# A change to a kernel

A Trainium2 kernel in raw Bass. Each change is traced through the code before it is run; then its result is given, and at the end why.

## The inputs

The reference program's inputs, by name, type and shape:

~~~text
L0_attn_x: float32 [8, 1024, 256]
L0_attn_ln_w: float32 [2, 256]
L0_attn_ln_b: float32 [2, 256]
L0_attn_in_proj_w: float32 [2, 1160, 256]
L0_attn_conv_w: float32 [2, 640, 4]
L0_attn_conv_b: float32 [2, 640]
L0_attn_dt_bias: float32 [2, 8]
L0_attn_A_log: float32 [2, 8]
L0_attn_D: float32 [2, 8]
L0_attn_rms_w: float32 [2, 512]
L0_attn_out_proj_w: float32 [2, 256, 512]
L0_ffn_qweights: int32 [6, 256, 256]
L0_ffn_scales: float32 [6, 256, 16]
L0_ffn_biases: float32 [6, 256]
L0_ffn_lora_a: float32 [6, 32, 256]
L0_ffn_lora_b: float32 [6, 256, 32]
L0_ffn_ln_gamma: float32 [3, 256]
L0_ffn_ln_beta: float32 [3, 256]
~~~

## The kernel

This version passes the check below. Parts that the changes do not touch are left out, as marked.

~~~python
from contextlib import ExitStack
import numpy as np
import concourse.bass as bass
from concourse import mybir
F32 = mybir.dt.float32
F32R = mybir.dt.float32r
BF16 = mybir.dt.bfloat16
I32 = mybir.dt.int32
ALU = mybir.AluOpType
ACT = mybir.ActivationFunctionType
P = 128
DM = 256
KD = DM // P
DI = 512
T = DI // P
NH = 8
HD = 64
# ... lines 18 to 21 left out
CHUNKS = LEN // P
NB = 4
GROUPS = SEQ // NB
ITEMS = CHUNKS * GROUPS
W = NB * P
HALO = TAPS - 1
EPS = 1e-5
QCONV = T + 1
PARTS = 3
ROWS = 64
BLOCKS = 3
RANK = 32
UNITS = 4
SLOTS = ITEMS * BLOCKS
# ... lines 36 to 38 left out
C_SEL = C_MASK + NH * P
# ... lines 40 to 43 left out
def constants():
# ... lines 45 to 49 left out
    for half in range(2):
        for dup in range(2):
            for part in range(PARTS):
                for h in range(NH):
                    row = ROWS * half + PARTS * NH * dup + NH * part + h
                    c[row, C_MASK + h * P:C_MASK + (h + 1) * P] = -1 if dup else 1
                    if not dup:
                        odd = h % 2
                        at = C_SEL + P * odd + HD * odd
                        c[row, at:at + HD] = 1
# ... lines 60 to 68 left out
def over_items(eng, step):
    for layer in range(LAYERS):
        for p in range(2):
            step(ITEMS * layer + p, layer, 0, p)
        with eng.Fori(0, CHUNKS - 2) as i:
            for p in range(2):
                step(2 * i + (ITEMS * layer + 2 + p), layer, i + 1, p)
        for p in range(2):
            step(ITEMS * layer + ITEMS - 2 + p, layer, CHUNKS - 1, p)
def follows(n, by):
    return not isinstance(n, int) or n + by < LAYERS * ITEMS
def layer_of(n, layer, by):
    return (n + by) // ITEMS if isinstance(n, int) else layer
def follows_any(n):
    return not isinstance(n, int) or n > 0
def starts_layer(n):
    return isinstance(n, int) and n % ITEMS == 0 and n < LAYERS * ITEMS
def ends_sequence(n):
    return isinstance(n, int) and n % ITEMS >= ITEMS - GROUPS
MOMENTS = ("sum2", "gap", "within", "gap2", "spread", "mean")
def moments(nc, dve, tiles, stats, mom, var, s_stats, s_mom, s_var, n, sign=1, ready=lambda b: None, factor=1.0, eps=EPS):
    for b in range(NB):
        ready(b)
        nc.vector.bn_stats(stats[:, b, :], tiles[b]).then_inc(s_stats, 1)
    combine(nc, dve, stats, mom, var, s_stats, s_mom, s_var, n, sign, factor, eps)
def combine(nc, dve, stats, mom, var, s_stats, s_mom, s_var, n, sign=1, factor=1.0, eps=EPS):
    at = {name: mom[:, i, :] for i, name in enumerate(MOMENTS)}
    dve.wait_ge(s_stats, NB * n + NB)
    nc.vector.tensor_tensor(at["gap"], stats[:, :, 1], stats[:, :, 4], ALU.subtract).then_inc(s_mom, 1)
    nc.vector.tensor_tensor(at["within"], stats[:, :, 2], stats[:, :, 5], ALU.add).then_inc(s_mom, 1)
    nc.vector.tensor_tensor(at["sum2"], stats[:, :, 1], stats[:, :, 4], ALU.add).then_inc(s_mom, 1)
    dve.wait_ge(s_mom, 6 * n + 1)
    nc.vector.tensor_tensor(at["gap2"], at["gap"], at["gap"], ALU.mult).then_inc(s_mom, 1)
    dve.wait_ge(s_mom, 6 * n + 4)
    nc.vector.scalar_tensor_tensor(at["spread"], at["gap2"], DM / 4.0, at["within"], ALU.mult, ALU.add).then_inc(s_mom, 1)
    nc.vector.tensor_scalar(at["mean"], at["sum2"], 0.5 * sign, None, ALU.mult).then_inc(s_mom, 1)
    dve.wait_ge(s_mom, 6 * n + 5)
    nc.vector.tensor_scalar(var, at["spread"], factor / DM, eps, ALU.mult, ALU.add).then_inc(s_var, 1)
# ... lines 107 to 111 left out
def mamba_layers(nc, x, h, out, w):
    with ExitStack() as ctx:
        def sb(name, shape, dt=F32):
            return ctx.enter_context(nc.sbuf_tensor(f"L_{name}", shape, dt))
        def bank(name):
            return ctx.enter_context(nc.psum_tensor(f"L_{name}", [P, 512], F32))
        def sem(name):
            return nc.alloc_semaphore(name=f"L_{name}")
# ... lines 120 to 126 left out
        def vector(layer, name, i=0, n=None):
            return vec[:, layer, V_AT[name] + i:V_AT[name] + (VECTORS[name] if n is None else i + n)]
# ... lines 129 to 136 left out
        hin = [sb(f"hin{p}", [P, NB, DM]) for p in range(2)]
        hres = [sb(f"hres{p}", [P, NB, DM]) for p in range(2)]
        var0, mean0, rstd0 = sb("var0", [P, NB]), [sb(f"mean0_{p}", [P, NB]) for p in range(2)], [sb(f"rstd0_{p}", [P, NB]) for p in range(2)]
        stats, mom, var, rstd, shift = sb("stats", [P, NB, 6]), sb("mom", [P, 6, NB]), sb("var", [P, NB]), sb("rstd", [P, NB]), sb("shift", [P, NB])
# ... lines 141 to 172 left out
        BIAS_AT = NB
        h_in = [sem(f"h_in{p}") for p in range(2)]
# ... lines 175 to 209 left out
        def _(sp):
            def load_in(n, layer, c, p):
                wait(sp, u_turned, KD * (n - 1))
                if layer > 0 and isinstance(n, int) and n < ITEMS + GROUPS + 1:
                    sp.wait_ge(stored, 16 * (n - ITEMS + 1))
                sp.dma_start(hin[p][:, :, :], item_tokens(src[layer], c, p)).then_inc(h_in[p], 16)
# ... lines 216 to 222 left out
            def step(n, layer, c, p):
# ... lines 224 to 229 left out
                if isinstance(n, int) and n == ITEMS:
                    sp.wait_ge(stored, 16 * ITEMS)
# ... lines 232 to 242 left out
            store(LAYERS * ITEMS - 1, LAYERS - 1, CHUNKS - 1, 1)
            sp.wait_ge(stored, 16 * LAYERS * ITEMS)
        @block.tensor
        def _(pe):
            def turn_u(n, p):
                pe.wait_ge(ln_done, n + 1)
                wait(pe, z_done, T * n)
                for kd in range(KD):
                    for b in range(NB):
                        last = nc.tensor.transpose(front[kd][:, b * P:(b + 1) * P], hin[p][:, b, kd * P:(kd + 1) * P], ident[:, :])
                    last.then_inc(u_turned, 1)
            def fold_bias(layer):
# ... lines 255 to 257 left out
                else:
                    pe.wait_ge(ss_done, ITEMS * layer - 1)
# ... lines 260 to 264 left out
                at = BIAS_AT + 2 * T + 1
                for kd in range(KD):
                    last = nc.tensor.matmul(ybank[1][:, at:at + NH], lnb_rows[:, kd, :], raw[:, kd, NPROJ - NH:NPROJ],
                                            start=kd == 0, stop=kd == KD - 1)
                last.then_inc(bias_summed, 1)
            def project_dt(n):
                if starts_layer(n):
                    pe.wait_ge(lo_ready, KD * (n // ITEMS + 1))
# ... lines 273 to 501 left out
            result(LAYERS * ITEMS - 1, LAYERS - 1, 1)
        @block.scalar
        def _(act):
            def norm(n, p):
                act.wait_ge(ln_shift, n + 1)
                for b in range(NB):
                    last = nc.scalar.activation(hin[p][:, b, :], hin[p][:, b, :], ACT.Identity, bias=shift[:, b:b + 1], scale=rstd[:, b:b + 1])
                last.then_inc(ln_done, 1)
            def round_u(n):
                for kd in range(KD):
# ... lines 512 to 514 left out
                    nc.scalar.activation(uhi[:, kd, :], front[kd][:, :], ACT.Copy).then_inc(u_hi, 1)
            def keep_dt(n):
# ... lines 517 to 520 left out
                nc.scalar.activation(dtT[0:NH, :], front[0][0:NH, :], ACT.Copy).then_inc(dt_kept, 1)
# ... lines 522 to 538 left out
            def keep_halo(n, g):
                act.wait_ge(x_raw, QCONV * n + QCONV)
                act.wait_ge(halo_set, n + 1)
                if isinstance(n, int) and n >= ITEMS and n % ITEMS < GROUPS:
                    act.wait_ge(halo_cleared, (n // ITEMS - 1) * GROUPS + g + 1)
                nc.scalar.activation(halo[g][:, :, :, :].rearrange("p q b i -> p (q b) i"),
                                     xpad[:, :, :, P:P + HALO].rearrange("p q b i -> p (q b) i"), ACT.Copy).then_inc(halo_kept, 1)
# ... lines 546 to 572 left out
            def keep_b(n):
                act.wait_ge(bt_turned, n + 1)
                wait(act, st_ready, 2 * n)
                nc.scalar.activation(bt[:, :, :], mix[1][:, :].rearrange("p (b c) -> p b c", b=NB)[:, :, 0:NS], ACT.Copy).then_inc(bt_done, 1)
# ... lines 577 to 582 left out
            def fold_weights(layer):
                act.wait_ge(raw_in, 16 * (layer + 1))
                wait(act, proj, N_PROJ * ITEMS * layer)
                for kd in range(KD):
                    nc.scalar.activation(whi[:, kd, :], raw[:, kd, :], ACT.Copy, scale=vector(layer, "ln_w", kd, 1)).then_inc(hi_ready, 1)
# ... lines 588 to 671 left out
        def _(pool):
# ... lines 673 to 675 left out
            def model_norm(n, p):
                wait(pool, res_normed, 2 * (n - 1))
                rsqrt(rstd0[p], var0, ln0_var, 2 * n + 1, ln0_rstd)
            def layer_norm(n):
                wait(pool, ln_done, n)
                rsqrt(rstd, var, ln_var, n, ln_rstd)
                pool.wait_ge(ln_rstd, n + 1)
                pool.wait_ge(ln_mom, 6 * n + 6)
                nc.gpsimd.tensor_tensor(shift[:, :], mom[:, 5, :], rstd[:, :], ALU.mult).then_inc(ln_shift, 1)
            def second_operands(n):
                pool.wait_ge(dops, 2 * n + 2)
                wait(pool, ec_ready, NB * n)
                nc.gpsimd.tensor_tensor(dmov[:, 1, :, :], dmovT[:, 1, :].unsqueeze(1).broadcast_to([P, NH, P]), mask[:, :, :],
                                        ALU.mult).then_inc(dmov2_done, 1)
            def add_squares(n, t):
                pool.wait_ge(y_sq, T * n + t + 1)
                wait(pool, sq_added, (T - 1) * n + t - 1)
                nc.gpsimd.tensor_tensor(sq[:, 0, :], sq[:, 0, :], sq[:, t, :], ALU.add).then_inc(sq_added, 1)
            def norm_residual(n, c, p):
# ... lines 695 to 699 left out
                nc.gpsimd.tensor_tensor(hres[p][:, :, :], hres[p][:, :, :], rstd0[p][:, :].unsqueeze(2).broadcast_to([P, NB, DM]),
                                        ALU.mult).then_inc(res_normed, 1)
            def gate(n, t):
                pool.wait_ge(y_skip, T * n + t + 1)
                pool.wait_ge(z_done, T * n + T)
                nc.gpsimd.tensor_tensor(yg[:, t, :], yg[:, t, :], sz[:, t, :], ALU.mult).then_inc(y_gated, 1)
            def first_tap(n, layer, p, i):
# ... lines 707 to 711 left out
                nc.gpsimd.tensor_tensor(xc[p][:, q, :].rearrange("p (b i) -> p b i", b=NB), xpad[:, q, :, 0:P],
                                        vector(layer, "conv_w", q * TAPS, 1).unsqueeze(2).broadcast_to([P, NB, P]), ALU.mult).then_inc(tap0, 1)
            def to_end(n, p, b):
# ... lines 715 to 718 left out
                nc.gpsimd.tensor_tensor(wx[:, b, :, :], dtx[:, b, :, :], decay[p][:, b, :].unsqueeze(2).broadcast_to([P, NH, HD]),
                                        ALU.mult).then_inc(wx_done, 1)
            def decay_state(n, p):
# ... lines 722 to 725 left out
                nc.gpsimd.tensor_tensor(sdec[:, :, :, :], state[p][:, :, :, :], sdecay[p][:, :, :].unsqueeze(3).broadcast_to([P, NB, T, HD]),
                                        ALU.mult).then_inc(sdec_done, 1)
# ... lines 728 to 778 left out
        def _(dve):
            def layer_moments(n, layer, c, p):
                dve.wait_ge(h_in[p], 16 * (CHUNKS * layer + c + 1))
                wait(dve, ln_shift, n)
                twice = dict(factor=1.0 + EPS, eps=EPS * EPS) if layer == 0 else {}
                moments(nc, dve, [hin[p][:, b, :] for b in range(NB)], stats, mom, var[:, :], ln_stats, ln_mom, ln_var, n, sign=-1, **twice)
                if layer == 0:
                    wait(dve, ln0_rstd, n)
                    wait(dve, res_normed, 2 * (n - 1))
                    nc.vector.tensor_scalar(mean0[p][:, :], mom[:, 0, :], 0.5, None, ALU.mult).then_inc(ln0_var, 1)
                    nc.vector.tensor_scalar(var0[:, :], mom[:, 4, :], 1.0 / DM, EPS, ALU.mult, ALU.add).then_inc(ln0_var, 1)
            def fold_rows(layer):
                dve.wait_ge(vec_in, 16)
                wait(dve, bias_summed, layer)
                for kd in range(KD):
                    nc.vector.tensor_scalar(lnb_rows[:, kd, :], ones[:, :], vector(layer, "ln_b", kd, 1), None, ALU.mult).then_inc(rows_ready, 1)
            def fold_weights(layer):
                for kd in range(KD):
                    dve.wait_ge(hi_ready, KD * layer + kd + 1)
                    nc.vector.scalar_tensor_tensor(wlo[:, kd, :], raw[:, kd, :], vector(layer, "ln_w", kd, 1), whi[:, kd, :].bitcast(F32),
                                                   ALU.mult, ALU.subtract).then_inc(lo_ready, 1)
            def keep_bias(layer):
# ... lines 801 to 803 left out
                nc.vector.tensor_tensor(cbias[:, layer, :], ybank[1][:, BIAS_AT + T:BIAS_AT + 2 * T + 1], now, ALU.mult).then_inc(cbias_scaled, 1)
                dve.wait_ge(cbias_scaled, layer + 1)
                nc.vector.tensor_tensor(cbias[:, layer, :], cbias[:, layer, :], vector(layer, "conv_b"), ALU.add)
                at = BIAS_AT + 2 * T + 1
                nc.vector.tensor_tensor(dtb[:, layer, :], ybank[1][:, at:at + NH], vector(layer, "dt_bias"), ALU.add).then_inc(bias_ready, 1)
            def fold_outputs(layer):
                dve.wait_ge(wo_in, 16 * LAYERS)
                for t in range(T):
                    last = nc.vector.tensor_scalar(wo[layer][:, t, :], wo[layer][:, t, :], vector(layer, "rms_w", t, 1), None, ALU.mult)
# ... lines 813 to 821 left out
            def bias_dt(n, layer):
# ... lines 823 to 825 left out
                nc.vector.tensor_tensor(dtraw[:, :, :], front[0][:, :].rearrange("p (b h) -> p b h", b=NB)[:, :, 0:NH],
                                        dtb[:, layer, :].unsqueeze(1).broadcast_to([P, NB, NH]), ALU.add).then_inc(dt_biased, 1)
            def finish_dt(n, layer, p):
                dve.wait_ge(dt_ln, n + 1)
                nc.vector.scalar_tensor_tensor(dtv[p][:, :, :], dtraw[:, :, :], 0.0, dtln[:, :, :], ALU.max, ALU.add).then_inc(dt_done, 1)
                dve.wait_ge(dt_done, n + 1)
                nc.vector.tensor_tensor(da[:, :, :], dtv[p][:, :, :], aneg[:, layer, :].unsqueeze(1).broadcast_to([P, NB, NH]),
                                        ALU.mult).then_inc(da_done, 1)
            def split_sums(n):
# ... lines 835 to 843 left out
                def beside(i):
                    at = (PARTS + i) * NB * NH
                    return front[0][:, at:at + NB * NH].rearrange("p (b h) -> p b h", b=NB)
# ... lines 847 to 857 left out
            def decay_operands(n):
# ... lines 859 to 861 left out
                for i, to in enumerate((dstat, dmovT)):
                    nc.vector.tensor_scalar(to[:, :, :].rearrange("p a j -> p (a j)"), turned, col[:, 2 * i:2 * i + 1], col[:, 2 * i + 1:2 * i + 2],
                                            ALU.mult, ALU.add).then_inc(dops, 1)
            def first_operands(n):
                dve.wait_ge(dops, 2 * n + 2)
                wait(dve, ec_ready, NB * n)
                nc.vector.tensor_tensor(dmov[:, 0, :, :], dmovT[:, 0, :].unsqueeze(1).broadcast_to([P, NH, P]), mask[:, :, :],
                                        ALU.mult).then_inc(dmov_done, 1)
# ... lines 870 to 876 left out
            def clear_halo(n, g):
                dve.wait_ge(halo_kept, n + 1)
                nc.vector.memset(halo[g][:, :, :, :], 0.0).then_inc(halo_cleared, 1)
                dve.wait_ge(halo_cleared, n // ITEMS * GROUPS + g + 1)
            def convolve(n, layer, p, i, step):
# ... lines 882 to 886 left out
                if step == 0:
                    dve.wait_ge(tap0, QCONV * n + i + 1)
                    nc.vector.scalar_tensor_tensor(acc, acc, weight(3), to, ALU.mult, ALU.add).then_inc(taps, 1)
                elif step == 1:
                    dve.wait_ge(taps, 3 * QCONV * n + 3 * i + 1)
                    nc.vector.scalar_tensor_tensor(acc, xpad[:, q, :, 1:1 + P], weight(1), acc, ALU.mult, ALU.add).then_inc(taps, 1)
                else:
                    dve.wait_ge(taps, 3 * QCONV * n + 3 * i + 2)
                    nc.vector.scalar_tensor_tensor(to, xpad[:, q, :, 2:2 + P], weight(2), acc, ALU.mult, ALU.add).then_inc(taps, 1)
            def mask_scores(n):
                dve.wait_ge(g_done, n + 1)
                nc.vector.tensor_tensor(gm[:, :, :], ybank[0][:, :].rearrange("p (b i) -> p b i", b=NB),
                                        tri[:, :].unsqueeze(1).broadcast_to([P, NB, P]), ALU.mult).then_inc(gm_done, 1)
            def weigh(n, q):
# ... lines 901 to 904 left out
                nc.vector.tensor_tensor(m[:, b, 4 * half:4 * half + 4, :], dbank[half][:, :].rearrange("p (h i) -> p h i", i=P),
                                        gm[:, b, :].unsqueeze(1).broadcast_to([P, NH // 2, P]), ALU.mult).then_inc(m_done, 1)
            def scale_x(n, p, b):
                dve.wait_ge(xt_done, NB * n + b + 1)
                nc.vector.tensor_tensor(dtx[:, b, :, :], mix[(b + 1) % 2][:, :].rearrange("p (h d) -> p h d", h=NH),
                                        dtv[p][:, b, :].unsqueeze(2).broadcast_to([P, NH, HD]), ALU.mult).then_inc(dtx_done, 1)
            def scale_c(n, b):
                dve.wait_ge(ec_exp, NB * n + b + 1)
                nc.vector.tensor_tensor(cs[:, b, :, :], mix[b % 2][:, :].rearrange("p (t i) -> p t i", t=T), cc[:, b * P:(b + 1) * P].unsqueeze(1).broadcast_to([P, T, P]),
                                        ALU.mult).then_inc(cs_done, 1)
            def skip(n, layer, p, t):
                dve.wait_ge(y_ready, T * n + t + 1)
                nc.vector.scalar_tensor_tensor(yg[:, t, :], xc[p][:, t, :], vector(layer, "D", t, 1), ybank[t % 2][:, :], ALU.mult, ALU.add).then_inc(y_skip, 1)
            def add_state(n, p, s):
# ... lines 919 to 925 left out
                nc.vector.tensor_tensor(state[p][:, 2 * s:2 * s + 2, :, :], mix[s][:, :].rearrange("p (b t d) -> p b t d", b=2, t=T),
                                        sdec[:, 2 * s:2 * s + 2, :, :], ALU.add).then_inc(state_done, 1)
            def mean_square(n):
                dve.wait_ge(ss_ready, n + 1)
                nc.vector.tensor_scalar(ssq[:, :], ybank[1][:, 0:NB], 1.0 / DI, EPS, ALU.mult, ALU.add).then_inc(ss_done, 1)
            def finish(n, layer, c, p, s):
# ... lines 932 to 938 left out
                for b in (2 * s, 2 * s + 1):
                    nc.vector.scalar_tensor_tensor(hres[p][:, b, :], mix[1 - s][:, (b % 2) * DM:(b % 2 + 1) * DM], rrms[:, b:b + 1],
                                                   hres[p][:, b, :], ALU.mult, ALU.add).then_inc(h_done, 1)
# ... lines 942 to 1056 left out
            nc.vector.tensor_scalar(aneg[:, :, :], aexp[:, :, :], -1.0, None, ALU.mult)
            front_part(0, 0)
            over_items(dve, step)
            finish(LAYERS * ITEMS - 1, LAYERS - 1, None, 1, 1)
def mlp(nc, h, x, out, w):
    with ExitStack() as keep:
        def sb(name, shape, dt=F32):
            return keep.enter_context(nc.sbuf_tensor(f"M_{name}", shape, dt))
        whi = sb("whi", [P, 2 * BLOCKS, KD, DM], F32R)
        wlo = sb("wlo", [P, 2 * BLOCKS, KD, DM], F32R)
        ident = sb("ident", [P, P])
        rowsel = sb("rowsel", [PARTS * 32, P], BF16)
        bias3 = sb("bias3", [PARTS * 32, BLOCKS, DM], BF16)
        bias = sb("bias", [P, BLOCKS, KD])
        gamma = sb("gamma", [P, BLOCKS, KD])
        beta = sb("beta", [P, BLOCKS, KD])
        power = sb("power", [P, NB])
        hin = [[sb(f"hin{u}_{p}", [P, NB, DM]) for p in range(2)] for u in range(UNITS)]
        xin = [sb(f"xin{u}", [P, NB, DM]) for u in range(UNITS)]
        h_in = [nc.alloc_semaphore(name=f"M_h_in{u}") for u in range(UNITS)]
        def load(sp, t):
            round_, u = divmod(t, UNITS)
            for to, of in ((hin[u][round_ % 2], h), (xin[u], x)):
                sp.dma_start(to[:, :, :], item_tokens(of, t // GROUPS, t % GROUPS)).then_inc(h_in[u], 16)
        prepare_mlp(nc, w, locals())
        mlp_items(nc, out, locals())
def prepare_mlp(nc, w, k):
# ... lines 1084 to 1086 left out
    N = 2 * BLOCKS
    with ExitStack() as ctx:
        def sb(name, shape, dt=F32):
            return ctx.enter_context(nc.sbuf_tensor(f"M_{name}", shape, dt))
        def sem(name):
            return nc.alloc_semaphore(name=f"M_{name}")
# ... lines 1093 to 1100 left out
        brow = sb("brow", [P, BLOCKS, DM])
        part = [sb(f"part{i}", [P, BLOCKS, DM], BF16) for i in range(PARTS)]
        rest = [sb(f"rest{i}", [P, BLOCKS, DM]) for i in range(PARTS - 1)]
# ... lines 1104 to 1107 left out
            sem(x) for x in ("loaded", "spreadout", "stepped", "scaled_done", "full_done", "hi_done", "lo_done"))
        split, prepared = sem("split"), sem("prepared")
        block = ctx.enter_context(nc.Block())
        loads = [
            (q[:, :, :, :], w["qweights"].rearrange("j (k p) o -> p j k o", p=P)),
            (scales[:, :, :], w["scales"].rearrange("j g o -> g j o")),
            (spread[:, :], w["spread"]),
            (la[:, :, :], w["lora_a"].rearrange("j r d -> r j d")),
            (lb[:, :, :], w["lora_b"].rearrange("j r o -> r j o")),
            (brow[:, :, :], w["biases"].rearrange("(m e) o -> e m o", e=2)[0].partition_broadcast(P)),
            (ident[:, :], w["constants"][:, C_IDENT:C_IDENT + P]),
            (rowself[:, :], w["rowsel"]),
            (gamma[:, :, :], w["gamma"].rearrange("m p k -> p m k")),
            (beta[:, :, :], w["beta"].rearrange("m p k -> p m k")),
        ]
        for m in range(BLOCKS):
            loads.append((bias[:, m, :], w["bias_columns"][2 * m + 1]))
        LOADED = 16 * len(loads)
        @block.sync
        def _(sp):
            for to, of in loads[0::2]:
                sp.dma_start(to, of).then_inc(loaded, 16)
            for t in range(UNITS):
                load(sp, t)
        @block.scalar
        def _(act):
            for to, of in loads[1::2]:
                act.dma_start(to, of).then_inc(loaded, 16)
            for j in range(N):
                act.wait_ge(full_done, j + 1)
                nc.scalar.activation(whi[:, j, :, :], full[:, j, :, :], ACT.Copy).then_inc(hi_done, 1)
        @block.tensor
        def _(pe):
            pe.wait_ge(loaded, LOADED)
            for j in range(N):
                wait(pe, full_done, j - 1)
                for kd in range(KD):
                    nc.tensor.matmul(scale_ps[j % 2][:, kd, :], spread[:, kd * P:(kd + 1) * P], scales[:, j, :], start=True, stop=True)
                    last = nc.tensor.matmul(lora_ps[j % 2][:, kd, :], la[:, j, kd * P:(kd + 1) * P], lb[:, j, :], start=True, stop=True)
                last.then_inc(spreadout, 1)
        @block.vector
        def _(dve):
            def low_part(j):
                dve.wait_ge(hi_done, j + 1)
                nc.vector.tensor_tensor(wlo[:, j, :, :], full[:, j, :, :], whi[:, j, :, :].bitcast(F32), ALU.subtract).then_inc(lo_done, 1)
            nc.vector.memset(power[:, :], -0.5)
            dve.wait_ge(loaded, LOADED)
            nc.vector.tensor_scalar(steps[:, :, :, :], q[:, :, :, :], 1.0 / 7.5, -1.0, ALU.mult, ALU.add).then_inc(stepped, 1)
            dve.wait_ge(stepped, 1)
            left = brow
            for i in range(PARTS):
                nc.vector.tensor_copy(part[i][:, :, :], left[:, :, :]).then_inc(split, 1)
                dve.wait_ge(split, 2 * i + 1)
                nc.vector.tensor_copy(bias3[32 * i:32 * i + 32, :, :], part[i][32 * i:32 * i + 32, :, :])
                if i < PARTS - 1:
                    nc.vector.tensor_tensor(rest[i][:, :, :], left[:, :, :], part[i][:, :, :], ALU.subtract).then_inc(split, 1)
                    dve.wait_ge(split, 2 * i + 2)
                    left = rest[i]
            nc.vector.tensor_copy(rowsel[:, :], rowself[:, :]).then_inc(prepared, 1)
            dve.wait_ge(prepared, 1)
            for j in range(N):
                dve.wait_ge(spreadout, j + 1)
                nc.vector.tensor_tensor(scaled[:, j % 2, :, :], steps[:, j, :, :], scale_ps[j % 2][:, :, :], ALU.mult).then_inc(scaled_done, 1)
                dve.wait_ge(scaled_done, j + 1)
                nc.vector.tensor_tensor(full[:, j, :, :], scaled[:, j % 2, :, :], lora_ps[j % 2][:, :, :], ALU.add).then_inc(full_done, 1)
                if j > 0:
                    low_part(j - 1)
            low_part(N - 1)
            dve.wait_ge(lo_done, N)
def mlp_items(nc, out, k):
    whi, wlo, ident, rowsel, bias3, bias, gamma, beta, power = (
        k[n] for n in ("whi", "wlo", "ident", "rowsel", "bias3", "bias", "gamma", "beta", "power"))
    hin, xin, h_in, load = (k[n] for n in ("hin", "xin", "h_in", "load"))
    with ExitStack() as ctx:
        def sb(name, shape, dt=F32):
            return [ctx.enter_context(nc.sbuf_tensor(f"M_{name}{u}", shape, dt)) for u in range(UNITS)]
        def sem(name):
            return nc.alloc_semaphore(name=f"M_{name}")
        normed = xin
        nrm, hT, g = sb("nrm", [P, NB, DM]), sb("hT", [P, KD, W]), sb("g", [P, KD, W])
# ... lines 1188 to 1201 stand in the diff
        stored = [sem(f"stored{u}") for u in range(UNITS)]
        LAST = BLOCKS - 1
        def block_of(n):
            return n % (UNITS * BLOCKS) // UNITS
        def item_of(n):
# ... lines 1207 to 1219 stand in the diff
                wait(sp, stored[u], 16 * (t // UNITS - 1))
                load(sp, t)
            def store(n):
                if not runs(n, LAST):
                    return
                t, u = item_of(n), n % UNITS
# ... lines 1226 to 1234 stand in the diff
                sp.wait_ge(stored[u], 16 * ITEMS // UNITS)
        @block.tensor
        def _(pe):
            def turn_in(n):
                if not runs(n, 0):
                    return
                t, u = item_of(n), n % UNITS
                pe.wait_ge(n0_done, t + 1)
                wait(pe, out_added, 2 * (t - UNITS + 1))
                for kd in range(KD):
                    for b in range(NB):
                        last = nc.tensor.transpose(lin[u][kd][:, b * P:(b + 1) * P], normed[u][:, b, kd * P:(kd + 1) * P], ident[:, :])
                    last.then_inc(in_turned, 1)
            def first_linear(n, half):
                if not runs(n):
                    return
                u, m = n % UNITS, block_of(n)
                if half == 0:
                    pe.wait_ge(h_lo, 2 * n + 2)
                for b in (2 * half, 2 * half + 1):
                    to = lin[u][half][:, (b % 2) * DM:(b % 2 + 1) * DM]
                    nc.tensor.matmul(to, rowsel[:, :], bias3[:, m, :], start=True, stop=False, skip_group_check=True)
                    passes = [(kd, a, ww) for kd in range(KD) for a, ww in ((ahi, whi), (ahi, wlo), (alo, whi))]
                    for j, (kd, a, ww) in enumerate(passes):
                        last = nc.tensor.matmul(to, a[u][:, kd, b * P:(b + 1) * P], ww[:, 2 * m, kd, :],
                                                start=False, stop=j == len(passes) - 1, skip_group_check=True)
                last.then_inc(first_done, 1)
            def turn_normed(n):
                if not runs(n):
                    return
                u = n % UNITS
                pe.wait_ge(b_normed, NB * n + NB)
                for kd in range(KD):
                    for b in range(NB):
                        last = nc.tensor.transpose(lin[u][kd][:, b * P:(b + 1) * P], nrm[u][:, b, kd * P:(kd + 1) * P], ident[:, :])
                    last.then_inc(b_turned, 1)
            def second_linear(n, o):
                if not runs(n):
                    return
                u, m = n % UNITS, block_of(n)
                if o == 0:
                    pe.wait_ge(g_lo, 2 * n + 2)
                passes = [(kd, ww, a) for kd in range(KD) for ww, a in ((whi, ahi), (wlo, ahi), (whi, alo))]
                for j, (kd, ww, a) in enumerate(passes):
                    last = nc.tensor.matmul(lin[u][o][:, :], ww[:, 2 * m + 1, kd, o * P:(o + 1) * P], a[u][:, kd, :],
                                            start=j == 0, stop=j == len(passes) - 1)
                last.then_inc(second_done, 1)
            def turn_out(n, half):
                if not runs(n, LAST):
                    return
                u = n % UNITS
                if half == 0:
                    pe.wait_ge(h_added, 2 * n + 2)
                for b in (2 * half, 2 * half + 1):
                    for kd in range(KD):
                        last = nc.tensor.transpose(lin[u][half][:, (b % 2) * DM + kd * P:(b % 2) * DM + (kd + 1) * P],
                                                   hT[u][:, kd, b * P:(b + 1) * P], ident[:, :])
                last.then_inc(out_turned, 1)
            def step(n):
                turn_in(n + 1)
                second_linear(n - 2, 0)
                turn_normed(n - 1)
                second_linear(n - 2, 1)
                first_linear(n + 1, 0)
                turn_out(n - 2, 0)
                turn_out(n - 2, 1)
                first_linear(n + 1, 1)
            for n in range(-8, SLOTS + 8):
                step(n)
        @block.scalar
        def _(act):
            def copy_in(n, kd):
                if not runs(n, 0):
                    return
                t, u = item_of(n), n % UNITS
                if kd == 0:
# ... lines 1311 to 1316 stand in the diff
                u = n % UNITS
                if b == 0:
                    act.wait_ge(b_shift, n + 1)
                nc.scalar.activation(nrm[u][:, b, :], lin[u][b // 2][:, (b % 2) * DM:(b % 2 + 1) * DM], ACT.Identity,
                                     bias=shift[u][:, b, :], scale=rstd[u][:, b, :]).then_inc(b_normed, 1)
            def gelu(n, kd):
                if not runs(n):
                    return
                u, m = n % UNITS, block_of(n)
                act.wait_ge(b_turned, 2 * n + kd + 1)
                nc.scalar.activation(g[u][:, kd, :], lin[u][kd][:, :], ACT.Gelu,
                                     bias=beta[:, m, kd:kd + 1], scale=gamma[:, m, kd:kd + 1]).then_inc(b_gelu, 1)
            def round_g(n, kd):
                if not runs(n):
                    return
                u = n % UNITS
                act.wait_ge(b_gelu, 2 * n + kd + 1)
                nc.scalar.activation(ahi[u][:, kd, :], g[u][:, kd, :], ACT.Copy).then_inc(g_hi, 1)
            def step(n):
                normalise(n - 2, 0)
# ... lines 1337 to 1344 stand in the diff
                round_g(n - 2, 1)
            for n in range(-8, SLOTS + 8):
# ... lines 1347 to 1356 stand in the diff
                if not runs(n):
                    return
                u = n % UNITS
# ... lines 1360 to 1367 stand in the diff
                u = n % UNITS
                pool.wait_ge(h_hi, 2 * n + kd + 1)
                nc.gpsimd.tensor_tensor(alo[u][:, kd, :], hT[u][:, kd, :], ahi[u][:, kd, :].bitcast(F32), ALU.subtract).then_inc(h_lo, 1)
            def rest_g(n, kd):
                if not runs(n):
                    return
                u = n % UNITS
                pool.wait_ge(g_hi, 2 * n + kd + 1)
                nc.gpsimd.tensor_tensor(alo[u][:, kd, :], g[u][:, kd, :], ahi[u][:, kd, :].bitcast(F32), ALU.subtract).then_inc(g_lo, 1)
            def step(n):
                rest_g(n - 2, 0)
# ... lines 1379 to 1427 stand in the diff
                u = n % UNITS
                if b % 2 == 0:
                    dve.wait_ge(first_done, 2 * n + b // 2 + 1)
                nc.vector.bn_stats(stats[u][:, b, :], lin[u][b // 2][:, (b % 2) * DM:(b % 2 + 1) * DM]).then_inc(b_stats, 1)
            def block_moments(n):
# ... lines 1433 to 1439 stand in the diff
                u, m = n % UNITS, block_of(n)
                dve.wait_ge(second_done, 2 * n + kd + 1)
                nc.vector.scalar_tensor_tensor(hT[u][:, kd, :], lin[u][kd][:, :], bias[:, m, kd:kd + 1], hT[u][:, kd, :],
                                               ALU.add, ALU.add).then_inc(h_added, 1)
            def add_out(n, j):
                if not runs(n, LAST):
                    return
                t, u = item_of(n), n % UNITS
                dve.wait_ge(out_turned, 2 * t + j + 1)
                nc.vector.tensor_tensor(held(n, u)[:, 2 * j:2 * j + 2, :], lin[u][j][:, :].rearrange("p (b d) -> p b d", b=2),
                                        held(n, u)[:, 2 * j:2 * j + 2, :], ALU.add).then_inc(out_added, 1)
# ... lines 1451 to 1472 stand in the diff
def program(nc, x, out, w):
    h = [nc.dram_tensor(f"h{i}", [SEQ, LEN, DM], F32, kind="Internal").ap() for i in range(2)]
    for phase in (
            lambda: mamba_layers(nc, x, h[0], h[1], w),
            lambda: mlp(nc, h[1], x, out, w)):
        with nc.cleanup_on_exit():
            phase()
def laid_out(inputs):
    spread = np.zeros((DM // QGROUP, DM), np.float32)
    spread[np.arange(DM) // QGROUP, np.arange(DM)] = 1
    rowsel = np.zeros((PARTS * 32, P), np.float32)
    rowsel[::32] = 1
    a = {n.split("_", 2)[2]: np.asarray(v) for n, v in inputs.items()}
    def swap(v):
        return v.transpose(0, 2, 1)
    def columns(v, rows=P):
        return swap(v.reshape(v.shape[0], -1, rows))
    def taps(v):
        return v.reshape(LAYERS, QCONV, P, TAPS).transpose(0, 2, 1, 3).reshape(LAYERS, P, QCONV * TAPS)
    def rows(v):
        return np.broadcast_to(v[:, None, :], (LAYERS, P, v.shape[1]))
    def heads(v):
        return np.repeat(columns(v, 2), HD, axis=1)
    vectors = {"ln_w": columns(a["ln_w"]), "ln_b": columns(a["ln_b"]), "rms_w": columns(a["rms_w"]), "conv_w": taps(a["conv_w"]),
               "conv_b": columns(a["conv_b"]), "dt_bias": rows(a["dt_bias"]), "A_log": rows(a["A_log"]), "D": heads(a["D"])}
    arrays = {
        "x": a["x"], "vectors": np.concatenate([vectors[n] for n in VECTORS], axis=2).transpose(1, 0, 2),
        "in_proj": swap(a["in_proj_w"]), "out_proj": swap(a["out_proj_w"]),
        "qweights": swap(a["qweights"]), "scales": swap(a["scales"]), "biases": a["biases"],
        "lora_a": a["lora_a"], "lora_b": swap(a["lora_b"]), "gamma": columns(a["ln_gamma"]), "beta": columns(a["ln_beta"]),
        "bias_columns": columns(a["biases"]),
        "constants": constants(), "spread": spread, "rowsel": rowsel,
    }
    return {f"in_{n}": np.ascontiguousarray(v) for n, v in arrays.items()}
def kernel(**inputs):
    import concourse.bacc as bacc
    from concourse.bass_utils import run_bass_kernel_spmd
    arrays = laid_out(inputs)
    nc = bacc.Bacc("TRN2", target_bir_lowering=False, num_devices=1)
    w = {n[3:]: nc.dram_tensor(n, v.shape, mybir.dt.from_np(v.dtype), kind="ExternalInput").ap() for n, v in arrays.items()}
    out = nc.dram_tensor("out", OUTPUT[0], F32, kind="ExternalOutput").ap()
    program(nc, w["x"], out, w)
    result = run_bass_kernel_spmd(nc, [arrays], core_ids=[0])
    return result.results[0]["out"]
~~~

## The check

Each version is built for the chip and then run in the instruction-level simulator with its race detector on. The run must end, and the outputs must be finite and agree with the reference within bounds. A version can fail by a data race, a semaphore race, a deadlock, NaN or inf, wrong values, a read of memory that it has not written, or a refusal by the build. The simulator fills memory that was never written with NaN and refuses most reads of bytes that still belong to an earlier tile.

## Change 1, to the kernel above

~~~diff
--- before.py
+++ after.py
@@ -1188,14 +1188,14 @@
         ahi, alo = sb("ahi", [P, KD, W], F32R), sb("alo", [P, KD, W], F32R)
         stats, var, rstd, shift = (sb(n, [P, NB, c]) for n, c in (("stats", 6), ("var", 1), ("rstd", 1), ("shift", 1)))
         stats0, var0, rstd0 = (sb(n, [P, NB, c]) for n, c in (("stats0_", 6), ("var0_", 1), ("rstd0_", 1)))
-        mom, mom0 = sb("mom", [P, 6, NB]), sb("mom0_", [P, 6, NB])
+        mv, mv0, mean = sb("mv", [P, NB, 2]), sb("mv0_", [P, NB, 2]), sb("mean", [P, NB])
         lin = [[ctx.enter_context(nc.psum_tensor(f"M_lin{u}{i}", [P, 512], F32)) for i in range(2)] for u in range(UNITS)]
         x1_done, n0_stats, n0_mom, n0_var, n0_rstd, n0_done = (sem(n) for n in ("x1_done", "n0_stats", "n0_mom", "n0_var", "n0_rstd", "n0_done"))
         in_turned, in_copied = sem("in_turned"), sem("in_copied")
         h_hi, h_lo = sem("h_hi"), sem("h_lo")
         first_done = sem("first_done")
         b_stats, b_mom, b_var, b_rstd, b_shift = (sem(n) for n in ("b_stats", "b_mom", "b_var", "b_rstd", "b_shift"))
-        b_normed = sem("b_normed")
+        b_mean, b_normed = sem("b_mean"), sem("b_normed")
         b_turned, b_gelu, g_hi, g_lo = (sem(n) for n in ("b_turned", "b_gelu", "g_hi", "g_lo"))
         second_done, h_added = sem("second_done"), sem("h_added")
         out_turned, out_added = sem("out_turned"), sem("out_added")
@@ -1207,13 +1207,22 @@
             return n // (UNITS * BLOCKS) * UNITS + n % UNITS
         def held(n, u):
             return hin[u][n // (UNITS * BLOCKS) % 2]
+        def held_by(t):
+            return hin[t % UNITS][t // UNITS % 2]
         def runs(n, m=None):
             return 0 <= n < SLOTS and m in (None, block_of(n))
+        def entering(n, first, later):
+            turns = UNITS * BLOCKS
+            if 0 <= n + first < UNITS:
+                return n + first
+            round_, at = divmod(n - later, turns)
+            t = UNITS * (round_ + 1) + at // 2
+            return t if n >= later and at % 2 == 0 and at < 2 * UNITS and t < ITEMS else None
         block = ctx.enter_context(nc.Block())
         @block.sync
         def _(sp):
             def load_item(n):
-                if not runs(n, 0):
+                if n < UNITS or not runs(n, 0):
                     return
                 t, u = item_of(n), n % UNITS
                 sp.wait_ge(in_turned, 2 * (t - UNITS + 1))
@@ -1226,9 +1235,8 @@
                 sp.wait_ge(out_added, 2 * t + 2)
                 sp.dma_start(item_tokens(out, t // GROUPS, t % GROUPS), held(n, u)[:, :, :]).then_inc(stored[u], 16)
             def step(n):
-                if n >= UNITS:
-                    load_item(n + 8)
                 store(n - 4)
+                load_item(n + 11)
             for n in range(0, SLOTS + 6):
                 step(n)
             for u in range(UNITS):
@@ -1311,6 +1319,16 @@
                     wait(act, out_turned, 2 * (t - UNITS + 1))
                 act.wait_ge(in_turned, 2 * t + kd + 1)
                 nc.scalar.activation(hT[u][:, kd, :], lin[u][kd][:, :], ACT.Copy).then_inc(in_copied, 1)
+            def round_h(n, kd):
+                if not runs(n):
+                    return
+                u = n % UNITS
+                if block_of(n) == 0:
+                    act.wait_ge(in_copied, 2 * item_of(n) + kd + 1)
+                else:
+                    act.wait_ge(second_done, 2 * (n - UNITS) + 2)
+                    act.wait_ge(h_added, 2 * (n - UNITS) + kd + 1)
+                nc.scalar.activation(ahi[u][:, kd, :], hT[u][:, kd, :], ACT.Copy).then_inc(h_hi, 1)
             def normalise(n, b):
                 if not runs(n):
                     return
@@ -1337,8 +1355,10 @@
                 normalise(n - 2, 1)
                 normalise(n - 2, 2)
                 copy_in(n, 0)
+                round_h(n, 0)
                 normalise(n - 2, 3)
                 copy_in(n, 1)
+                round_h(n, 1)
                 gelu(n - 2, 0)
                 round_g(n - 2, 0)
                 gelu(n - 2, 1)
@@ -1347,10 +1367,10 @@
                 step(n)
         @block.gpsimd
         def _(pool):
-            def scale_in(n):
-                if not runs(n, 0):
-                    return
-                t, u = item_of(n), n % UNITS
+            def scale_in(t):
+                if t is None:
+                    return
+                u = t % UNITS
                 pool.wait_ge(n0_var, t + 1)
                 nc.gpsimd.tensor_tensor(rstd0[u][:, :, 0], var0[u][:, :, 0], power[:, :], ALU.pow).then_inc(n0_rstd, 1)
             def block_scale(n):
@@ -1360,8 +1380,8 @@
                 pool.wait_ge(b_var, n + 1)
                 nc.gpsimd.tensor_tensor(rstd[u][:, :, 0], var[u][:, :, 0], power[:, :], ALU.pow).then_inc(b_rstd, 1)
                 pool.wait_ge(b_rstd, n + 1)
-                pool.wait_ge(b_mom, 6 * n + 6)
-                nc.gpsimd.tensor_tensor(shift[u][:, :, 0], mom[u][:, 5, :], rstd[u][:, :, 0], ALU.mult).then_inc(b_shift, 1)
+                pool.wait_ge(b_mean, n + 1)
+                nc.gpsimd.tensor_tensor(shift[u][:, :, 0], mean[u][:, :], rstd[u][:, :, 0], ALU.mult).then_inc(b_shift, 1)
             def rest_h(n, kd):
                 if not runs(n):
                     return
@@ -1379,49 +1399,44 @@
                 rest_g(n - 2, 1)
                 rest_h(n + 1, 0)
                 rest_h(n + 1, 1)
-                scale_in(n + 2)
+                scale_in(entering(n, 2, 4))
                 block_scale(n)
             for n in range(-8, SLOTS + 8):
                 step(n)
         @block.vector
         def _(dve):
-            def add_x(n):
-                if not runs(n, 0):
-                    return
-                u = n % UNITS
-                dve.wait_ge(h_in[u], 32 * (n // (UNITS * BLOCKS) + 1))
-                nc.vector.tensor_tensor(held(n, u)[:, :, :], held(n, u)[:, :, :], xin[u][:, :, :], ALU.add).then_inc(x1_done, 1)
-            def in_stats(n, b):
-                if not runs(n, 0):
-                    return
-                t, u = item_of(n), n % UNITS
+            def add_x(t):
+                if t is None:
+                    return
+                u = t % UNITS
+                dve.wait_ge(h_in[u], 32 * (t // UNITS + 1))
+                nc.vector.tensor_tensor(held_by(t)[:, :, :], held_by(t)[:, :, :], xin[u][:, :, :], ALU.add).then_inc(x1_done, 1)
+            def in_stats(t, b):
+                if t is None:
+                    return
+                u = t % UNITS
                 if b == 0:
                     dve.wait_ge(x1_done, t + 1)
-                nc.vector.bn_stats(stats0[u][:, b, :], held(n, u)[:, b, :]).then_inc(n0_stats, 1)
-            def in_moments(n):
-                if not runs(n, 0):
-                    return
-                u = n % UNITS
-                combine(nc, dve, stats0[u], mom0[u], var0[u][:, :, 0], n0_stats, n0_mom, n0_var, item_of(n))
-            def norm_in(n):
-                if not runs(n, 0):
-                    return
-                t, u = item_of(n), n % UNITS
+                nc.vector.bn_stats(stats0[u][:, b, :], held_by(t)[:, b, :]).then_inc(n0_stats, 1)
+            def in_moments(t):
+                if t is None:
+                    return
+                u = t % UNITS
+                dve.wait_ge(n0_stats, NB * t + NB)
+                for b in range(NB):
+                    nc.vector.bn_aggr(mv0[u][:, b, :], stats0[u][:, b, :]).then_inc(n0_mom, 1)
+                dve.wait_ge(n0_mom, NB * t + NB)
+                nc.vector.tensor_scalar(var0[u][:, :, 0], mv0[u][:, :, 1], EPS, None, ALU.add).then_inc(n0_var, 1)
+            def norm_in(t):
+                if t is None:
+                    return
+                u = t % UNITS
                 dve.wait_ge(n0_rstd, t + 1)
-                dve.wait_ge(n0_mom, 6 * t + 6)
+                dve.wait_ge(n0_mom, NB * t + NB)
                 for b in range(NB):
-                    last = nc.vector.tensor_scalar(normed[u][:, b, :], held(n, u)[:, b, :], mom0[u][:, 5, b:b + 1], rstd0[u][:, b, :],
+                    last = nc.vector.tensor_scalar(normed[u][:, b, :], held_by(t)[:, b, :], mv0[u][:, b, 0:1], rstd0[u][:, b, :],
                                                    ALU.subtract, ALU.mult)
                 last.then_inc(n0_done, 1)
-            def round_h(n, kd):
-                if not runs(n):
-                    return
-                u = n % UNITS
-                if block_of(n) == 0:
-                    dve.wait_ge(in_copied, 2 * item_of(n) + kd + 1)
-                else:
-                    dve.wait_ge(h_added, 2 * (n - UNITS) + kd + 1)
-                nc.vector.tensor_copy(ahi[u][:, kd, :], hT[u][:, kd, :]).then_inc(h_hi, 1)
             def block_stats(n, b):
                 if not runs(n):
                     return
@@ -1433,7 +1448,12 @@
                 if not runs(n):
                     return
                 u = n % UNITS
-                combine(nc, dve, stats[u], mom[u], var[u][:, :, 0], b_stats, b_mom, b_var, n, sign=-1)
+                dve.wait_ge(b_stats, NB * n + NB)
+                for b in range(NB):
+                    nc.vector.bn_aggr(mv[u][:, b, :], stats[u][:, b, :]).then_inc(b_mom, 1)
+                dve.wait_ge(b_mom, NB * n + NB)
+                nc.vector.tensor_scalar(var[u][:, :, 0], mv[u][:, :, 1], EPS, None, ALU.add).then_inc(b_var, 1)
+                nc.vector.tensor_scalar(mean[u][:, :], mv[u][:, :, 0], -1.0, None, ALU.mult).then_inc(b_mean, 1)
             def add_h(n, kd):
                 if not runs(n):
                     return
@@ -1451,22 +1471,20 @@
             def step(n):
                 block_moments(n - 1)
                 add_h(n - 3, 0)
-                norm_in(n + 1)
-                in_stats(n + 2, 0)
                 add_h(n - 3, 1)
-                add_x(n + 7)
-                in_stats(n + 2, 1)
+                norm_in(entering(n, 1, 5))
+                add_x(entering(n, 7, 3))
+                in_stats(entering(n, 2, 4), 0)
+                in_stats(entering(n, 2, 4), 1)
                 add_out(n - 3, 0)
                 add_out(n - 3, 1)
-                in_stats(n + 2, 2)
-                in_stats(n + 2, 3)
                 block_stats(n, 0)
-                in_moments(n + 2)
+                in_stats(entering(n, 2, 4), 2)
                 block_stats(n, 1)
-                round_h(n + 1, 0)
+                in_stats(entering(n, 2, 4), 3)
                 block_stats(n, 2)
+                in_moments(entering(n, 2, 4))
                 block_stats(n, 3)
-                round_h(n + 1, 1)
             for n in range(-8, SLOTS + 8):
                 step(n)
 OUTPUT = ((SEQ, LEN, DM), "float32")
~~~

### Trace

**Step 1. Hunks in order.**
- Tensors: `mom`, `mom0` are replaced by `mv`, `mv0` ([P,4,2]) and `mean` ([P,4]), one per unit; semaphore `b_mean` is added.
- Helpers: `held_by(t)` and `entering(n, first, later)` are added. `load_item` now skips `n < UNITS`.
- SP step: `store(n - 4)`, then `load_item(n + 11)`.
- ACT: `round_h(n, kd)` moves here from DVE, with an extra `second_done` wait. It touches `ahi`, `hT`, `h_hi`.
- Pool: `scale_in` takes an item; `block_scale` waits on `b_mean` and reads `mean`.
- DVE: `add_x`, `in_stats`, `in_moments`, `norm_in` take an item. Both moment routines use `bn_aggr`. The step order changes, and `round_h` goes.

**Step 2. Which items `entering` yields.** `over_items` uses two groups per chunk, so SEQ is 8. A round is 12 slots and 4 items.
- `add_x(entering(n,7,3))`: items 0..3 at n=-7..-4; items 4,5,6,7 at n=3,5,7,9; item 8 at n=15.
- `in_stats`, `in_moments`, `scale_in` (2,4): items 0..3 at -2..1; items 4..7 at 4,6,8,10; item 8 at 16.
- `norm_in` (1,5): items 0..3 at -1..2; items 4..7 at 5,7,9,11; item 8 at 17.

Each item comes once and in ascending order, so counts such as `x1_done >= t + 1` fit. `t < ITEMS` ends the sequence. For item 4, DVE runs add at 3, stats at 4 and norm at 5, before PE's `turn_in(12)` at step 11.

**Step 3. Loads.** Can a load overwrite a live buffer? `load_item(n + 11)` gives slots 12..15 (items 4..7) at SP steps 1..4 and slots 24..27 (items 8..11) at 13..16. Items 0..3 come from preparation.
- Item 4 writes `xin[0]` and `hin[0][1]`. `wait_ge(in_turned, 2 * (t - UNITS + 1))` is 2, so item 0's `normed[0]` has been transposed, and its add and norm precede that. `hin[0][1]` has no earlier tenant.
- Item 8 writes `hin[0][0]`. `stored[0] >= 16` covers item 0's output DMA, issued at step 12, before this load at step 13. `in_turned >= 10` covers item 4's use of `xin[0]`.
- Item 11 loads at step 16 and `store(11)` is at 15. In the next round `store(20)` is at 24 and item 12's load at 25, with `stored[0] >= 32`.

Could `h_in[0]` be filled by another load? Item 4 loads after item 0 was added, and item 8 after item 4 was transposed, so 32, 64 and 96 each need the full pair of DMAs.

**Step 4. `round_h` on ACT, data hazards.** Block 0 waits `in_copied >= 2*item + kd + 1`, ordering the read of `hT` after the same engine's copy. Other blocks wait `h_added >= 2*(n-4)+kd+1`.

The removed DVE version stood after both `add_h` calls, so it had both halves of `second_linear` finished. Is PE still reading `ahi[u]` when kd=0 is rounded? `second_linear(n-4, 1)` reads both kd planes, and `h_added` for kd=0 shows only half 0. `act.wait_ge(second_done, 2 * (n - UNITS) + 2)` supplies the missing half. In block 0, `in_copied` follows `in_turned`, whose transposes follow the earlier matmuls; the Trainium skill's TensorE page says MATMULs start and complete in program order.

`alo[u]`: Pool's `rest_h` waits `h_hi`, so it inherits the same protection. `round_g(n)` overwrites `ahi` after `b_turned`, which follows `first_linear(n)`. `add_h(n)` rewrites `hT` after `second_done(n)`, downstream of `h_hi` and `h_lo`. Only ACT increments `h_hi` now, in slot order. The F32 read and F32R output through `ACT.Copy` match `round_g`'s operands.

**Step 5. PSUM banks.** `first_linear(n,0)` waits `h_lo >= 2n+2`, thus both `h_hi`, thus both `in_copied` or both `h_added`. The ACT and DVE reads of `lin[u][0..1]` have ended. `turn_in(12)` waits `out_added >= 2`, so DVE has released unit 0's banks. `normalise` starts after `b_shift`, hence after all four `bn_stats` reads. No two engines share a bank at once on these paths.

**Step 6. Moments.** `combine` reads means at 1 and 4, within-sums at 2 and 5, and forms (within + 64·gap²)/256, the population variance. `bn_aggr` on six values gives mean and variance into two; adding EPS yields the same `var`. `mean` is multiplied by -1, matching `sign=-1`; `norm_in` subtracts `mv0[..., 0:1]`, the positive mean, as `mom0` row 5 was. The Trainium skill does not describe `bn_aggr`'s layout; this reading matches the [mean, variance] use of columns 0 and 1.

Counts: four `b_mom` per slot, waited at 4n+4; four `n0_mom` per item, waited at 4t+4. Both the variance and `mean` instructions follow the `b_mom` wait. Pool waits `b_var` and `b_mean` at n+1 before reading. No `6 *` wait remains on these semaphores. The scalar operands are FP32 [P,1] in SBUF, one dtype.

**Step 7. Reuse of the small tensors.** Item 4 rewrites `stats0[0]`, `mv0[0]`, `var0[0]` at n=4. Item 0's norm preceded `n0_done`, `in_turned`, the load, `h_in` and `add_x(4)`, a full chain; Pool's read of `var0[0]` ended before `n0_rstd`. `mean[u]` and `mv[u]` for slot n+4 follow `first_done(n+4)`, downstream of slot n's `b_shift`. Space shrinks: 192 bytes of moments per unit become 80.

**Step 8. Does a cycle appear?** At a middle slot n:
- ACT step n `round_h(n)` needs `h_added(n-4)`, from DVE step n-1, and `second_done(n-4)`, from PE step n-2. Its preceding `normalise(n-2)` needs Pool step n-2 and DVE step n-1's first call.
- Pool step n-1 `rest_h(n)` needs that ACT work; `scale_in` after it needs DVE step n-1's `in_moments`, which waits at most on `first_done(n-1)`, PE step n-2.
- PE step n-1 needs ACT step n's norm and rounding, and for `turn_out(n-3)` DVE step n's `add_h`, which precedes `add_out` and `block_stats(n)`.
- DVE step n's `norm_in`, placed before `add_out`, needs Pool step n-1's `scale_in`; that path reaches DVE step n-1 and PE's early `turn_in(n)`, not DVE's later calls.

Round start: `turn_in(12)` at PE 11 needs `add_out(8)` in DVE 11. That follows `norm_in(7)`, needing Pool 10 and `round_h(11)`, which rest on DVE 10 and PE 9. No return to PE 11. Item 8's `add_x` at DVE 15 needs SP 13, which needs `out_added >= 4` from DVE 12 and `in_turned >= 10` from PE 11. First trips: `norm_in(1)` at DVE 0 needs Pool -1, `round_h(0)`, `turn_in(0)` and `norm_in(0)` at DVE -1. The last store, slot SLOTS-1, is at SP step SLOTS+3, inside the range.

**Step 9. Forecast.** No fault was met. The riskiest new access is ACT overwriting `ahi[u]` while PE may still read it for the second half; `act.wait_ge(second_done, 2 * (n - UNITS) + 2)` closes it. The remaining doubt is `bn_aggr`'s exact operand handling. The version is expected to pass.

Verdict before the run: it passes the check (chance of passing: 88 in 100).

### Result

The version passed the check. It also gave the right result on a Trainium2 chip.

## Why change 1 passed

A near version failed with a data race:

~~~text
RaceCondition: Single-core race (core 0)
WRITE(M_ahi0) without proper synchronization with prior op READ(M_ahi0) which is PE instruction #6892, but this WRITE is only synchronized with PE instructions through #6890.
Prior Instruction I-9141 :  PE Matmult out=[dt.float32@M_lin01_set:[[512, 128], [1, 512]]] in=[dt.float32r@M_ahi0_set:[[1024, 128], [1, 512]], dt.float32r@M_wlo_set+640:[[3072, 128], [1, 128]]] start_tensor_calc=False stop_tensor_calc=False tile_size=(128, 128) tile_position=(0, 0) 
[cut]
~~~

From that version to this one:

~~~diff
--- before.py
+++ after.py
@@ -1327,4 +1327,5 @@
                     act.wait_ge(in_copied, 2 * item_of(n) + kd + 1)
                 else:
+                    act.wait_ge(second_done, 2 * (n - UNITS) + 2)
                     act.wait_ge(h_added, 2 * (n - UNITS) + kd + 1)
                 nc.scalar.activation(ahi[u][:, kd, :], hT[u][:, kd, :], ACT.Copy).then_inc(h_hi, 1)
~~~

The riskiest move is `round_h` going from the Vector engine to the Scalar engine. In the kernel before, it stood behind both `add_h` calls on one queue, and `add_h(n - 3, 1)` waits for both halves of `second_linear`. On the Scalar engine, kd=0 waits for `h_added >= 2 * (n - UNITS) + 1`, which proves only half 0. Half 1 also reads both planes of `ahi[u]`. The line `act.wait_ge(second_done, 2 * (n - UNITS) + 2)` restores the missing order, and `alo` inherits it through `h_hi`.

The near version lacks exactly that line. Its message names a PE read of `M_ahi0` into `M_lin01` with `M_wlo_set+640`. Offset 640 is 512 + 128, so j=1, kd=0, o=1: the `wlo` pass of half 1 in block 0. The message does not name the writing call; it is likely kd=0 of `round_h` for the next block. The write was ordered only through #6890, likely the end of the transposes of `turn_normed` that sit between the halves, since `gelu` had waited for them.

The rule comes from the code and the message: a semaphore raised by the first half says nothing of the later half's reads.

The trace in hindsight. The forecast was right. Step 4 decided it: it asked whether PE still reads `ahi[u]` when kd=0 is rounded, saw that `h_added` shows only half 0, and named the `second_done` wait that closes it. The near version's race is that same pair. Recounted: items 4 to 7 are added at n=3, 5, 7, 9; item 8 loads at SP step 13; 192 bytes per unit become 80; the last store is at SLOTS+3. Step 6 rested on a guess about the output layout of `bn_aggr`; the pass settles it for these inputs, and the run on the chip agrees. The absence of a cycle in step 8 is confirmed too.

To carry over. When an instruction that overwrites a shared matmul operand moves to another engine, list what its old place in the queue implied. Check that its waits cover the last matmul reading each plane, not just the matmul half whose result it needs.
